# A change to a kernel

A Trainium2 kernel in Tile. Each change is traced through the code before it is run; then its result is given, and at the end why.

## The inputs

From the reference program:

~~~python
kernel_name = 'mk_flamingo_gated_d1_seqx_r2_7afba2'
~~~

The reference program's inputs, by name, type and shape:

~~~text
x: float32 [8, 512, 1024]
ctx_2048: float32 [8, 512, 1024]
mask_Bx1x2048_fk1: float32 [8, 1, 1024]
g_xattn: float32 [1]
g_ffn: float32 [1]
L0_xattn_Wq: float32 [512, 512]
L0_xattn_bq: float32 [512]
L0_xattn_Wk: float32 [512, 512]
L0_xattn_bk: float32 [512]
L0_xattn_Wv: float32 [512, 512]
L0_xattn_bv: float32 [512]
L0_ffn_input2: float32 [1024, 1024]
L0_ffn_scale: float32 []
L0_ffn_scale1: float32 []
~~~

## The kernel

This version passes the check below. Parts that the changes do not touch are left out, as marked.

~~~python
from contextlib import ExitStack
import concourse.bass as bass
import concourse.tile as tile
from concourse import mybir
from concourse.masks import make_identity
from concourse._compat import with_exitstack
F32 = mybir.dt.float32
FR = mybir.dt.float32r
BF = mybir.dt.bfloat16
I32 = mybir.dt.int32
AF = mybir.ActivationFunctionType
ALU = mybir.AluOpType
AX = mybir.AxisListType
PSUM = bass.MemoryType.PSUM
DRAM = bass.MemoryType.DRAM
NB, C, T, H, D = 8, 512, 1024, 16, 32
NG = 4
HG = 4
EPS = 1e-5
BIG = 1000.0
KS = 101
KM = 103
RND = 1.5 * 2.0 ** 20
QSUB = 2.0 ** -6
EARLY = (2, 1, 2, 1)
def n_early(b, g):
    return 0 if b == NB - 1 else EARLY[g]
def on_dve(n0, j, p):
    if n0 == 2:
        return j == 7
    if n0 == 1:
        return p == 1 and j in (4, 7)
    return j in (4, 7) or (p == 1 and j == 2)
@with_exitstack
def tile_gated_xattn_ffn(
    ctx: ExitStack,
    tc: tile.TileContext,
    x: bass.AP,
# ... lines 39 to 52 left out
):
    nc = tc.nc
    isq = 1.0 / (D ** 0.5)
    ET = mybir.EngineType
    ctx.enter_context(tc.manual_schedule(engines={ET.PE, ET.Activation, ET.DVE, ET.Pool}))
    const = ctx.enter_context(tc.tile_pool(name="const", bufs=1))
    dram = ctx.enter_context(tc.tile_pool(name="dram", bufs=1, space=DRAM))
    qhd = [dram.tile([C, T], F32, name=f"qh{b}") for b in range(NB)]
    qld = [dram.tile([C, T], F32, name=f"ql{b}") for b in range(NB)]
    khd = [dram.tile([C, T], F32, name=f"kh{b}") for b in range(NB)]
    kld = [dram.tile([C, T], F32, name=f"kl{b}") for b in range(NB)]
    vd = [dram.tile([T, C], F32, name=f"v{b}") for b in range(NB)]
    mqd = dram.tile([NB, 5, T], F32, name="mqd")
    mkd = dram.tile([NB, 7, T], F32, name="mkd")
    msd = [dram.tile([H, 2, T], F32, name=f"ms{b}") for b in range(NB)]
    rsd = [dram.tile([H, T], F32, name=f"rs{b}") for b in range(NB)]
    rid = [dram.tile([H, T], F32, name=f"ri{b}") for b in range(NB)]
    ident = const.tile([128, 128], F32, name="ident")
    make_identity(nc, ident)
    identb = const.tile([128, 128], BF, name="identb")
    nc.vector.tensor_copy(identb, ident)
    ones = const.tile([128, D], F32, name="ones")
    nc.vector.memset(ones, 1.0)
    nhalf = const.tile([128, 1], F32, name="nhalf")
    nc.vector.memset(nhalf, -0.5)
    def col(ap1, name):
        t = const.tile([128, 1], F32, name=name)
        nc.sync.dma_start(out=t, in_=ap1.partition_broadcast(128))
        return t
# ... lines 82 to 87 left out
    rsc = const.tile([128, 1], F32, name="rsc")
    nc.vector.reciprocal(rsc, sc)
    nc.vector.tensor_tensor(tf, tf, rsc, ALU.mult)
    rsc1 = const.tile([128, 1], F32, name="rsc1")
    nc.vector.reciprocal(rsc1, sc1)
    nc.vector.tensor_tensor(tf, tf, rsc1, ALU.mult)
    q2 = const.tile([128, T // 128, T], BF, name="q2")
    smc = const.tile([128, NB, T // 128], F32, name="smc")
    nc.sync.dma_start(out=smc, in_=mask.rearrange("b o (j p) -> p (b o) j", p=128))
    tm64 = const.tile([64, NB * 2, 32], F32, name="tm64")
# ... lines 98 to 102 left out
    nc.vector.tensor_scalar(tm64, tm64, tg[0:64], None, ALU.mult)
    def load_k(kt, b, h0, n):
        hs = khd[b][h0 * D:(h0 + n) * D, :].rearrange("(h d) t -> d h t", d=D)
        ls = kld[b][h0 * D:(h0 + n) * D, :].rearrange("(h d) t -> d h t", d=D)
        nc.sync.dma_start(out=kt[0:32, 0:n, :], in_=hs)
        nc.sync.dma_start(out=kt[32:64, 0:n, :], in_=hs)
        nc.sync.dma_start(out=kt[64:96, 0:n, :], in_=ls)
        nc.sync.dma_start(
            out=kt[96:103, 0:n, :], in_=mkd[b].unsqueeze(1).broadcast_to([7, n, T])
        )
    def load_q(qt, b, h0, n, t0, tn):
        hs = qhd[b][h0 * D:(h0 + n) * D, t0:t0 + tn].rearrange("(h d) t -> d h t", d=D)
        ls = qld[b][h0 * D:(h0 + n) * D, t0:t0 + tn].rearrange("(h d) t -> d h t", d=D)
        nc.sync.dma_start(out=qt[0:32, 0:n, :], in_=ls)
        nc.sync.dma_start(out=qt[32:64, 0:n, :], in_=hs)
        nc.sync.dma_start(out=qt[64:96, 0:n, :], in_=hs)
        nc.sync.dma_start(
            out=qt[96:101, 0:n, :],
            in_=mqd[b][:, t0:t0 + tn].unsqueeze(1).broadcast_to([5, n, tn]),
        )
    def quant0(y, t):
        nc.vector.tensor_scalar(
            t.bitcast(I32), y.bitcast(I32), 0x7F800000, None, ALU.bitwise_and
        )
        nc.vector.tensor_scalar(t, t, QSUB, RND, ALU.max, ALU.mult)
        nc.gpsimd.tensor_tensor(y, y, t, ALU.add)
    def quant1(y, t, q):
        nc.vector.tensor_tensor(q, y, t, ALU.subtract)
    with ExitStack() as actx:
        wp = actx.enter_context(tc.tile_pool(name="w", bufs=1))
        xraw = actx.enter_context(tc.tile_pool(name="xraw", bufs=2))
        craw = actx.enter_context(tc.tile_pool(name="craw", bufs=2))
        xcp = actx.enter_context(tc.tile_pool(name="xc", bufs=16))
        stg = actx.enter_context(tc.tile_pool(name="stg", bufs=2))
        tmp_ = actx.enter_context(tc.tile_pool(name="tmb", bufs=2))
        ekp = actx.enter_context(tc.tile_pool(name="ek", bufs=2))
        junk = actx.enter_context(tc.tile_pool(name="junk", bufs=2))
        sm = actx.enter_context(tc.tile_pool(name="sma", bufs=2))
        pp = actx.enter_context(tc.tile_pool(name="pp", bufs=3, space=PSUM))
        pq = actx.enter_context(tc.tile_pool(name="pq", bufs=2, space=PSUM))
# ... lines 143 to 147 left out
        def tm_load(b):
            t = tmp_.tile([128, T], F32, name="tmb")
            nc.sync.dma_start(out=t, in_=mask[b, 0].partition_broadcast(128))
            tmb[b] = t
        def prep_w(nm, w, s):
            hi = wp.tile([128, 4, C], FR, name=f"w{nm}h")
            lo = wp.tile([128, 4, C], FR, name=f"w{nm}l")
            for c in range(4):
                raw = stg.tile([128, C], F32, name="full")
# ... lines 157 to 164 left out
        def prep_bias(nm, bb, s):
            t = wp.tile([128, 4], F32, name=f"b{nm}c")
            nc.sync.dma_start(out=t, in_=bb.rearrange("(o p) -> p o", p=128))
            if s is not None:
                nc.vector.tensor_scalar(t, t, s, None, ALU.mult)
            bcol[nm] = t
        def px_load(b, c):
            xr = xraw.tile([128, T], F32, name="xr")
            nc.sync.dma_start(out=xr, in_=x[b, bass.ts(c, 128), :])
            xst[b, c] = [xr]
        def px1(b, c, h):
            if h == 0:
                xst[b, c].append(sm.tile([128, 2, 6], F32, name="bst"))
            xr, st = xst[b, c][0:2]
            nc.vector.bn_stats(st[:, h, :], xr[:, bass.ts(h, 512)])
        def px2(b, c):
            st = xst[b, c][1]
            mv = sm.tile([128, 2], F32, name="bmv")
            nc.vector.bn_aggr(mv, st.rearrange("p a b -> p (a b)"))
            w = sm.tile([128, 4], F32, name="bw")
# ... lines 185 to 195 left out
        def px3(b, c, h):
            xr, _, r, nb = xst[b, c]
            xs = xr[:, bass.ts(h, 512)]
            nc.scalar.activation(xs, xs, AF.Identity, bias=nb, scale=r)
        def px4(b, c, h):
            xs = xst[b, c][0][:, bass.ts(h, 512)]
            nc.gpsimd.tensor_tensor(xs, xs, tmb[b][:, bass.ts(h, 512)], ALU.mult)
        def px5(b, c, h):
            xs = xst[b, c][0][:, bass.ts(h, 512)]
            t = xcp.tile([128, 2, 512], FR, name="xc")
            nc.scalar.copy(t[:, 0, :], xs)
            xc["x", b, c, h] = t
        def px6(b, c, h):
            xs = xst[b, c][0][:, bass.ts(h, 512)]
            t = xc["x", b, c, h]
            nc.gpsimd.tensor_tensor(
                t[:, 1, :], xs, t[:, 0, :].bitcast(F32), ALU.subtract
            )
        cst = {}
        def pc1(b, c, h):
            cr = craw.tile([128, 512], F32, name="cr")
            nc.sync.dma_start(out=cr, in_=src[b, bass.ts(c, 128), bass.ts(h, 512)])
            cst[b, c, h] = cr
        def pc2(b, c, h):
            cr = cst[b, c, h]
            nc.gpsimd.tensor_tensor(cr, cr, tmb[b][:, bass.ts(h, 512)], ALU.mult)
        def pc3(b, c, h):
            t = xcp.tile([128, 2, 512], FR, name="xc")
            nc.scalar.copy(t[:, 0, :], cst[b, c, h])
            xc["c", b, c, h] = t
        def pc4(b, c, h):
            t = xc["c", b, c, h]
            nc.gpsimd.tensor_tensor(
                t[:, 1, :], cst[b, c, h], t[:, 0, :].bitcast(F32), ALU.subtract
            )
        def mask_rows():
            f = stg.tile([64, 4, 128], F32, name="full")
            m8 = f[:, 3, :]
            nc.sync.dma_start(out=m8, in_=mask.rearrange("b o (a c) -> (b o a) c", c=128))
            mr = ekp.tile([64, 12, 128], FR, name="ekt")
# ... lines 236 to 259 left out
        def q2a(k):
            w = ekp.tile([128, 2, T], F32, name="ekt")
            nc.sync.dma_start(out=w[:, 0, :], in_=in2[bass.ts(k, 128), :])
            nc.vector.tensor_scalar(w[:, 0, :], w[:, 0, :], sc1, None, ALU.mult)
            quant0(w[:, 0, :], w[:, 1, :])
            q2s[k] = w
        def q2b(k):
            quant1(q2s[k][:, 0, :], q2s[k][:, 1, :], q2[:, k, :])
        PASSES = ((0, 0), (0, 1), (1, 0))
        def chain_mm(ch, ps, n0, n1):
            kind, b, o, h = ch
            for n in range(n0, n1):
                wi, xi = PASSES[n // 4]
                c = n % 4
                if kind == "v":
                    lhsT = xc["c", b, c, h][:, xi, bass.ts(o, 128)]
                    rhs = wt["v"][wi][:, c, :]
                else:
                    lhsT = wt[kind][wi][:, c, bass.ts(o, 128)]
                    rhs = xc["x" if kind == "q" else "c", b, c, h][:, xi, :]
                nc.tensor.matmul(
                    out=ps, lhsT=lhsT, rhs=rhs, start=(n == 0), stop=(n == 11)
                )
        evs = {}
        def ev1(ch, ps):
            kind, b, o, h = ch
            full = stg.tile([128, 512], F32, name="full")
            evs[ch] = [full]
            if kind == "v":
                j = 4 * h + o
                nc.vector.scalar_tensor_tensor(
                    full, bvb, smc[:, b, j:j + 1], ps, ALU.mult, ALU.add
                )
                nc.sync.dma_start(out=vd[b][bass.ts(j, 128), :], in_=full)
            else:
                nc.vector.scalar_tensor_tensor(
                    full, tmb[b][:, bass.ts(h, 512)], bcol[kind][:, o:o + 1], ps,
                    ALU.mult, ALU.add,
                )
        def ev2(ch):
            hi = stg.tile([128, 512], FR, name="hi")
            nc.scalar.copy(hi, evs[ch][0])
            evs[ch].append(hi)
        def ev3(ch):
            kind, b, o, h = ch
            full, hi = evs.pop(ch)
            lo = stg.tile([128, 512], FR, name="lo")
            nc.gpsimd.tensor_tensor(lo, full, hi.bitcast(F32), ALU.subtract)
            dh, dl = (qhd, qld) if kind == "q" else (khd, kld)
            nc.sync.dma_start(
                out=dh[b][bass.ts(o, 128), bass.ts(h, 512)], in_=hi.bitcast(F32)
            )
            nc.sync.dma_start(
                out=dl[b][bass.ts(o, 128), bass.ts(h, 512)], in_=lo.bitcast(F32)
            )
        exq = []
        def early(b):
            ld, tiles = {}, []
            for g in range(NG):
                n = n_early(b, g)
                if n == 0:
                    continue
                box = {}
                def load(b=b, g=g, n=n, box=box):
                    kt = ekp.tile([KM, 2, T], F32, name="ekt")
                    load_k(kt, b, g * HG, n)
                    qt = ekp.tile([KS, 2, T], F32, name="eqt")
                    load_q(qt, b, g * HG, n, 0, T)
                    box["k"], box["q"] = kt, qt
                    box["st"] = sm.tile([128, 2, n, 8], F32, name="est")
                def tl(i, tt, b=b, g=g, n=n, box=box):
                    kt, qt, st = box["k"], box["q"], box["st"]
                    ps = pp.tile([128, T], F32, name="pp")
                    for h in range(2):
                        nc.tensor.matmul(
                            out=ps[:, bass.ts(h, 512)],
                            lhsT=qt[0:KS, i, bass.ts(tt, 128)].bitcast(FR),
                            rhs=kt[0:KS, i, bass.ts(h, 512)].bitcast(FR),
                            start=True,
                            stop=True,
                        )
                    nm = st[:, 0, i, tt:tt + 1]
                    nc.vector.tensor_reduce(nm, ps, AX.X, ALU.max, negate=True)
                    def ex():
                        jk = junk.tile([128, T], BF, name="jk")
                        nc.scalar.activation(
                            jk, ps, AF.Exp, bias=nm, accum_out=st[:, 1, i, tt:tt + 1]
                        )
                    exq.append(ex)
                def fin1(n=n, box=box):
                    st = box["st"]
                    tp = pp.tile([128, T], F32, name="pp")
                    for z in range(2):
                        nc.tensor.transpose(
                            tp[0:n * 8, bass.ts(z, 128)],
                            st[:, z].rearrange("p i t -> p (i t)"),
                            ident,
                        )
                    box["tp"] = tp
                def fin2(b=b, g=g, n=n, box=box):
                    tp, nr, h0 = box["tp"], n * 8, g * HG
                    me = sm.tile([16, 2, 128], FR, name="emh")
                    nc.vector.tensor_copy(me[0:nr, 0, :], tp[0:nr, 0:128])
                    nc.vector.tensor_tensor(
                        me[0:nr, 1, :], tp[0:nr, 0:128], me[0:nr, 0, :].bitcast(F32), ALU.subtract
                    )
                    rr = sm.tile([16, 128], F32, name="err")
                    nc.vector.tensor_copy(rr[0:nr], tp[0:nr, 128:256])
                    for i in range(n):
                        nc.sync.dma_start(
                            out=msd[b][h0 + i].rearrange("z (a c) -> a z c", c=128),
                            in_=me[bass.ts(i, 8)].bitcast(F32),
                        )
                    nc.sync.dma_start(
                        out=rsd[b][h0:h0 + n, :].rearrange("h (a c) -> (h a) c", c=128),
                        in_=rr[0:nr],
                    )
                k0 = len(tiles)
                ld.setdefault(max(0, k0 - 12), []).append(load)
                for i in range(n):
                    for tt in range(8):
                        tiles.append((lambda i=i, tt=tt, tl=tl: tl(i, tt), None))
                tiles[-1] = (tiles[-1][0], (fin1, fin2))
            return ld, tiles
        todo = {}
        def at(i, fn, *a):
            todo.setdefault(i, []).append((fn, a))
        def run(i):
            for fn, a in todo.pop(i, ()):
                fn(*a)
# ... lines 390 to 394 left out
        for c in range(4):
# ... lines 396 to 400 left out
            for f in (px3, px4, px5, px6):
                f(0, c, 0)
                f(0, c, 1)
        prep_w("k", wkT, None)
        prep_bias("k", bk, None)
        prep_w("v", wvT, None)
        bvb = wp.tile([128, C], F32, name="bvb")
        nc.sync.dma_start(out=bvb, in_=bv.partition_broadcast(128))
# ... lines 409 to 411 left out
        NSUB = 72
        for b in range(NB):
# ... lines 414 to 418 left out
            if b + 1 < NB:
                at(z + 6, tm_load, b + 1)
                for c in range(4):
                    y = z + 16 + 8 * c
# ... lines 423 to 435 left out
        for b in range(NB):
            chains = [("q", b, o, h) for h in range(2) for o in range(4)]
            for h in range(2):
                chains += [("k", b, o, h) for o in range(4)]
                chains += [("v", b, o, h) for o in range(4)]
            ld, tiles = early(b - 1) if b > 0 else ({}, [])
            nx = 0
            for f in ld.pop(0, ()):
                f()
            for i, ch in enumerate(chains):
                ps = pq.tile([128, 512], F32, name="pq")
                for k in range(3):
                    sub = b * NSUB + 3 * i + k
                    chain_mm(ch, ps, 4 * k, 4 * k + 4)
                    want = -(-(3 * i + k + 1) * len(tiles) // NSUB)
                    new = None
                    if nx < want:
                        for f in ld.pop(nx, ()):
                            f()
                        tiles[nx][0]()
                        at(sub + 1, exq.pop())
                        if tiles[nx][1] is not None:
                            f1, f2 = tiles[nx][1]
                            at(sub + 5, f1)
                            at(sub + 6, f2)
                        nx += 1
                    run(sub)
                at(sub + 1, ev1, ch, ps)
                if ch[0] != "v":
                    at(sub + 2, ev2, ch)
                    at(sub + 3, ev3, ch)
        for i in range(NB * NSUB, NB * NSUB + 12):
            run(i)
    kp = ctx.enter_context(tc.tile_pool(name="kst", bufs=2))
    qp_ = ctx.enter_context(tc.tile_pool(name="qst", bufs=3))
    vp = ctx.enter_context(tc.tile_pool(name="vp", bufs=9))
    pt = ctx.enter_context(tc.tile_pool(name="pt", bufs=8))
    ap_ = ctx.enter_context(tc.tile_pool(name="acc", bufs=2))
    tp_ = ctx.enter_context(tc.tile_pool(name="tail", bufs=1))
    xp = ctx.enter_context(tc.tile_pool(name="xp", bufs=2))
    op_ = ctx.enter_context(tc.tile_pool(name="ob", bufs=2))
    smb = ctx.enter_context(tc.tile_pool(name="smb", bufs=4))
    p_pre = ctx.enter_context(tc.tile_pool(name="p_pre", bufs=2, space=PSUM))
    p_qk = ctx.enter_context(tc.tile_pool(name="p_qk", bufs=2, space=PSUM))
    p_av = ctx.enter_context(tc.tile_pool(name="p_av", bufs=1, space=PSUM))
    p_m = ctx.enter_context(tc.tile_pool(name="p_m", bufs=1, space=PSUM))
    units = [(b, g, hf) for b in range(NB) for g in range(NG) for hf in range(2)]
    NU = len(units)
    NS = 8 * NU
    ktile = {}
    qtile = {}
    vt = {}
    xt = {}
    sched = {}
    def at(s, pos, fn):
        sched.setdefault((s, pos), []).append(fn)
    def run(s, pos):
        for fn in sched.pop((s, pos), ()):
            fn()
    def load_unit(u):
        b, g, hf = units[u]
        if hf == 0:
            kt = kp.tile([KM, HG, T], F32, name="kt")
            load_k(kt, b, g * HG, HG)
            ktile[b, g] = kt
        qt = qp_.tile([KM, HG, 512], F32, name="qt")
        load_q(qt, b, g * HG, HG, hf * 512, 512)
        n = n_early(b, g)
        if n:
            nc.sync.dma_start(
                out=qt[101:103, 0:n, :],
                in_=msd[b][g * HG:g * HG + n, :, bass.ts(hf, 512)].rearrange(
                    "h r t -> r h t"
                ),
            )
        qtile[u] = qt
    def load_x(b, g):
        t = xp.tile([128, T], F32, name="xt")
        nc.sync.dma_start(out=t, in_=x[b, bass.ts(g, 128), :])
        xt[b, g] = t
    def load_v(b, j):
        t = vp.tile([128, C], F32, name="vt")
        nc.sync.dma_start(out=t, in_=vd[b][bass.ts(j, 128), :])
        vt[b, j] = t
    def pre_atoms(u):
        b, g, hf = units[u]
        n0 = n_early(b, g)
        n = HG - n0
        box = {}
        def one(i, tt, sh):
            if "mx" not in box:
                box["mx"] = smb.tile([128, n, 4, 2], F32, name="mx")
            ps = p_pre.tile([128, 512], F32, name="ps_pre")
            nc.tensor.matmul(
                out=ps,
                lhsT=qtile[u][0:KS, n0 + i, bass.ts(tt, 128)].bitcast(FR),
                rhs=ktile[b, g][0:KS, n0 + i, bass.ts(sh, 512)].bitcast(FR),
                start=True,
                stop=True,
            )
            nc.vector.tensor_reduce(
                box["mx"][:, i, tt, sh:sh + 1], ps, AX.X, ALU.max
            )
        def fin0():
            nm = smb.tile([128, n, 4], F32, name="nm")
            nc.vector.tensor_reduce(nm, box["mx"], AX.X, ALU.max, negate=True)
            box["nm"] = nm
        def fin1():
            nr = n * 4
            tp = p_pre.tile([128, 512], F32, name="ps_pre")
            nc.tensor.transpose(
                tp[0:nr, 0:128], box["nm"].rearrange("p i t -> p (i t)"), ident
            )
            mh = smb.tile([16, 2, 128], FR, name="mh")
            nc.vector.tensor_copy(mh[0:nr, 0, :], tp[0:nr, 0:128])
            nc.vector.tensor_tensor(
                mh[0:nr, 1, :], tp[0:nr, 0:128], mh[0:nr, 0, :].bitcast(F32), ALU.subtract
            )
            for i in range(n):
                h = g * HG + n0 + i
                nc.sync.dma_start(
                    out=msd[b][h, :, bass.ts(hf, 512)].rearrange("z (a c) -> a z c", c=128),
                    in_=mh[bass.ts(i, 4)].bitcast(F32),
                )
            nc.sync.dma_start(
                out=qtile[u][101:103, n0:HG, :],
                in_=msd[b][g * HG + n0:(g + 1) * HG, :, bass.ts(hf, 512)].rearrange(
                    "h r t -> r h t"
                ),
            )
        atoms = [
            lambda i=i, tt=tt, sh=sh: one(i, tt, sh)
            for i in range(n) for tt in range(4) for sh in range(2)
        ]
        return atoms, fin0, fin1
    tails = {}
    bst = {}
    avs_ = {}
    accs = {}
    rcs = {}
    def av_out(u):
        t = op_.tile([128, 512], F32, name="av_sb")
        nc.scalar.copy(t, avs_[u])
        avs_[u] = t
    def sums0(u):
        b, g, hf = units[u]
        n0 = n_early(b, g)
        ps = p_m.tile([128, 512], F32, name="ps_m")
        for i in range(n0, HG):
            nc.tensor.matmul(
                out=ps[bass.ts(i, D), :],
                lhsT=ones,
                rhs=accs[u][:, i - n0, :],
                start=True,
                stop=True,
            )
        rcs[u] = ps
    def sums1(u):
        b, g, hf = units[u]
        n0 = n_early(b, g)
        hs = bass.ts(hf, 512)
        t = op_.tile([128, 512], F32, name="sm_sb")
        for lo, hi in (((0, 4),) if n0 == 0 else ((1, 2), (2, 4)) if n0 == 1 else ((2, 4),)):
            nc.scalar.copy(t[lo * D:hi * D, :], rcs[u][lo * D:hi * D, :])
        for i in range(n0, HG):
            nc.sync.dma_start(
                out=rsd[b][g * HG + i:g * HG + i + 1, hs], in_=t[i * D:i * D + 1, :]
            )
        r = smb.tile([64, 32], F32, name="r64")
        nc.sync.dma_start(
            out=r,
            in_=rsd[b][g * HG:(g + 1) * HG, hs].rearrange("h (a c) -> h a c", c=32),
        )
        rcs[u] = r
    def sums2(u):
        b, g, hf = units[u]
        r = rcs[u]
        nc.vector.reciprocal(r, r)
        nc.vector.tensor_tensor(r, r, tm64[:, 2 * b + hf, :], ALU.mult)
        nc.sync.dma_start(
            out=rid[b][g * HG:(g + 1) * HG, bass.ts(hf, 512)].rearrange(
                "h (a c) -> h a c", c=32
            ),
            in_=r,
        )
        rec = op_.tile([128, 512], F32, name="rec")
        for i in range(HG):
            nc.sync.dma_start(
                out=rec[bass.ts(i, D), :],
                in_=rid[b][g * HG + i, bass.ts(hf, 512)].partition_broadcast(D),
            )
        rcs[u] = rec
    def resid0(u):
        t = avs_[u]
        nc.vector.tensor_tensor(t, t, rcs[u], ALU.mult)
    def resid1(u):
        b, g, hf = units[u]
        xs = xt[b, g][:, bass.ts(hf, 512)]
        nc.vector.tensor_tensor(xs, xs, avs_[u], ALU.add)
    def stat(u):
        b, g, hf = units[u]
        if hf == 0:
            bst[b, g] = smb.tile([128, 2, 6], F32, name="st2")
        nc.vector.bn_stats(bst[b, g][:, hf, :], xt[b, g][:, bass.ts(hf, 512)])
    def ln2a(b, g):
        mv = smb.tile([128, 2], F32, name="mv2")
        nc.vector.bn_aggr(mv, bst[b, g].rearrange("p a b -> p (a b)"))
        w = smb.tile([128, 3], F32, name="w2")
        ve, r, u = (w[:, i:i + 1] for i in range(3))
        e = nc.gpsimd
        e.tensor_scalar(ve, mv[:, 1:2], EPS, None, ALU.add)
        e.tensor_tensor(r, ve, nhalf, ALU.pow)
        e.tensor_tensor(u, r, r, ALU.mult)
        e.tensor_tensor(u, u, ve, ALU.mult)
        e.tensor_scalar(u, u, -0.5, 1.5, ALU.mult, ALU.add)
        e.tensor_tensor(r, r, u, ALU.mult)
        e.tensor_tensor(r, r, sc, ALU.mult)
        tails[b, g] = [mv, r]
    def ln2b(b, g):
        mv, r = tails[b, g]
        y = tp_.tile([128, T], F32, name="y")
        nc.vector.tensor_scalar(y, xt[b, g], mv[:, 0:1], r, ALU.subtract, ALU.mult)
        tails[b, g] = [y]
    def ln2q(b, g, z):
        if z == 0:
            tails[b, g].append(tp_.tile([128, T], F32, name="yt"))
        y, t = tails[b, g]
        if z == 0:
            nc.vector.tensor_scalar(
                t.bitcast(I32), y.bitcast(I32), 0x7F800000, None, ALU.bitwise_and
            )
        elif z == 1:
            nc.vector.tensor_scalar(t, t, QSUB, RND, ALU.max, ALU.mult)
        else:
            nc.gpsimd.tensor_tensor(y, y, t, ALU.add)
    def ln2c(b, g):
        q1 = tp_.tile([128, T], BF, name="q1")
        quant1(*tails[b, g], q1)
        tails[b, g] = q1
    def trq(b, g, k0):
        q1 = tails[b, g][0] if k0 else tails[b, g]
        if k0 == 0:
            tails[b, g] = (q1, p_m.tile([128, T], BF, name="ps_m"))
        ps = tails[b, g][1]
        for k in range(k0, k0 + 4):
            nc.tensor.transpose(ps[:, bass.ts(k, 128)], q1[:, bass.ts(k, 128)], identb)
    def trc(b, g):
        q1T = tp_.tile([128, 8, 128], BF, name="q1T")
        nc.scalar.copy(q1T.rearrange("p a b -> p (a b)"), tails[b, g][1])
        tails[b, g] = [q1T, None]
    def ffn(b, g, nh, k0):
        if k0 == 0:
            tails[b, g][1] = p_m.tile([128, 512], F32, name="ps_m")
        q1T, ps = tails[b, g]
        for k in range(k0, k0 + 2):
            nc.tensor.matmul(
                out=ps,
                lhsT=q1T[:, k, :],
                rhs=q2[:, k, bass.ts(nh, 512)],
                start=(k == 0),
                stop=(k == 7),
            )
    def fin(b, g, nh):
        o = op_.tile([128, 512], F32, name="o")
        nc.vector.scalar_tensor_tensor(
            o, tails[b, g][1], tf, xt[b, g][:, bass.ts(nh, 512)], ALU.mult, ALU.add
        )
        nc.sync.dma_start(out=out[b, bass.ts(g, 128), bass.ts(nh, 512)], in_=o)
    load_unit(0)
    load_unit(1)
    load_x(0, 0)
    for j in range(8):
        load_v(0, j)
    for u in range(NU):
        b, g, hf = units[u]
        s0 = 8 * u
        e = s0 + 7
        atoms, f0, f1 = pre_atoms(u)
        if u == 0:
            for a in atoms:
                a()
            f0()
            f1()
        else:
            base = s0 - 12 if u > 1 else s0 - 8
            cnt = s0 - 4 - base
            for i, a in enumerate(atoms):
                k = i * cnt * 3 // len(atoms)
                at(base + k // 3, 1 + k % 3, a)
            at(base + cnt, 1, f0)
            at(base + cnt, 3, f1)
        if u + 2 < NU:
            at(s0, 0, lambda u=u: load_unit(u + 2))
        if hf == 0:
            at(s0 + 9, 0, lambda b=b, g=g: load_x(b, g))
        for d, pos, f in (
            (1, 4, av_out), (2, 3, sums0), (3, 2, sums1), (6, 1, sums2),
            (9, 1, resid0), (9, 2, resid1), (10, 1, stat),
        ):
            at(e + d, pos, lambda f=f, u=u: f(u))
        if hf == 1:
            p = (b, g)
            at(e + 10, 3, lambda p=p: ln2a(*p))
            at(e + 12, 1, lambda p=p: ln2b(*p))
            at(e + 12, 2, lambda p=p: ln2q(*p, 0))
            at(e + 12, 3, lambda p=p: ln2q(*p, 1))
            at(e + 12, 4, lambda p=p: ln2q(*p, 2))
            at(e + 14, 3, lambda p=p: ln2c(*p))
            at(e + 15, 2, lambda p=p: trq(*p, 0))
            at(e + 15, 3, lambda p=p: trq(*p, 4))
            at(e + 16, 1, lambda p=p: trc(*p))
            for nh in range(2):
                for k in range(4):
                    q = 3 * (e + 16) + 2 + 6 * nh + k
                    if nh == 1:
                        q += 9
                    at(q // 3, 1 + q % 3, lambda p=p, nh=nh, k=k: ffn(*p, nh, 2 * k))
                q = 3 * (e + 16) + 7 + 6 * nh + (9 if nh else 0)
                at(q // 3, 1 + q % 3, lambda p=p, nh=nh: fin(*p, nh))
    pend = None
    for s in range(NS + 32):
        u, j = divmod(s, 8)
        live = s < NS
        run(s, 0)
        new = None
        if live:
            b, g, hf = units[u]
            n0 = n_early(b, g)
            if j == 0:
                accs[u] = ap_.tile([128, HG - n0, 512], F32, name="acc")
                first = {}
            pts = []
        for p in range(2):
            if live:
                ps = p_qk.tile([128, 2, 512], F32, name="ps_qk")
                for i in range(2):
                    h = 2 * p + i
                    nc.tensor.matmul(
                        out=ps[:, i, :],
                        lhsT=ktile[b, g][0:KM, h, bass.ts(j, 128)].bitcast(FR),
                        rhs=qtile[u][0:KM, h, :].bitcast(FR),
                        start=True,
                        stop=True,
                    )
                P = pt.tile([128, 2, 512], F32, name="P")
                nc.scalar.activation(P, ps, AF.Exp)
                pts.append(P)
            run(s, 1 + p)
        def adds(j, pts, n0, acc, first):
            for p in range(2):
                lo = max(n0, 2 * p)
                hi = 2 * p + 2
                if lo >= hi:
                    continue
                dst = acc[:, lo - n0:hi - n0, :]
                sl = pts[p][:, lo - 2 * p:hi - 2 * p, :]
                if j == 0:
                    first[p] = sl
                    continue
                a = first[p] if j == 1 else dst
                e = nc.vector if on_dve(n0, j, p) else nc.gpsimd
                e.tensor_tensor(dst, a, sl, ALU.add)
        def av(j, pts, u, b, g):
            if j == 0:
                avs_[u] = p_av.tile([128, 512], F32, name="ps_av")
            for h in range(HG):
                nc.tensor.matmul(
                    out=avs_[u][bass.ts(h, D), :],
                    lhsT=vt[b, j][:, bass.ds((g * HG + h) * D, D)],
                    rhs=pts[h // 2][:, h % 2, :],
                    start=(j == 0),
                    stop=(j == 7),
                )
        if pend is not None:
            av(*pend[0])
            adds(*pend[1])
        pend = ((j, pts, u, b, g), (j, pts, n0, accs[u], first)) if live else None
        run(s, 3)
        run(s, 4)
        if live and g == NG - 1 and hf == 1 and b + 1 < NB and j > 0:
            load_v(b + 1, j - 1)
        if live and g == 0 and hf == 0 and b > 0 and j == 0:
            load_v(b, 7)
_INS = [
# ... lines 820 to 823 left out
_OUTS = [((8, 512, 1024), "float32")]
def kernel(**inputs):
# ... lines 826 to 832 left out
    for name in _INS:
        a = _np.asarray(inputs[name])
        if name in ("L0_xattn_Wq", "L0_xattn_Wk", "L0_xattn_Wv"):
            a = a.T
        a = _np.ascontiguousarray(a.reshape(1) if a.ndim == 0 else a)
        arrays[f"in_{name}_dram"] = a
        args.append(nc.dram_tensor(f"in_{name}_dram", a.shape, _mybir.dt.from_np(a.dtype), kind="ExternalInput").ap())
    for i, (shape, dtype) in enumerate(_OUTS):
        dt = _mybir.dt.from_np(_np.dtype(dtype))
        args.append(nc.dram_tensor(f"out_{i}_dram", shape, dt, kind="ExternalOutput").ap())
    with _tile.TileContext(nc) as tc:
        tile_gated_xattn_ffn(tc, *args)
    r = _run(nc, [arrays], core_ids=[0])
    got = tuple(r.results[0][f"out_{i}_dram"] for i in range(len(_OUTS)))
    return got[0]
~~~

## The check

Each version is built for the chip and then run in the instruction-level simulator with its race detector on. The run must end, and the outputs must be finite and agree with the reference within bounds. A version can fail by a data race, a semaphore race, a deadlock, NaN or inf, wrong values, a read of memory that it has not written, or a refusal by the build. The simulator fills memory that was never written with NaN and refuses most reads of bytes that still belong to an earlier tile. Tile gives a tile its slot at its first write; tiles of one tag take their slots in the order in which the code first writes them, while other ready work may be reordered; a deadlock over slots is found when the kernel is built.

## Change 1, to the kernel above

~~~diff
--- before.py
+++ after.py
@@ -22,15 +22,15 @@
 KM = 103
 RND = 1.5 * 2.0 ** 20
 QSUB = 2.0 ** -6
-EARLY = (2, 1, 2, 1)
-def n_early(b, g):
-    return 0 if b == NB - 1 else EARLY[g]
-def on_dve(n0, j, p):
-    if n0 == 2:
-        return j == 7
-    if n0 == 1:
-        return p == 1 and j in (4, 7)
-    return j in (4, 7) or (p == 1 and j == 2)
+EARLY = (4, 2, 0, 0)
+def early_tiles(b, i):
+    return 0 if b == NB - 1 else EARLY[i]
+def late_heads(b):
+    return [i for i in range(HG) if early_tiles(b, i) < 4]
+def add_on_dve(b, j, p):
+    if b == NB - 1:
+        return j in (1, 2) or (p == 0 and j == 3)
+    return p == 1 and j in (1, 2)
 @with_exitstack
 def tile_gated_xattn_ffn(
     ctx: ExitStack,
@@ -315,19 +315,24 @@
         exq = []
         def early(b):
             ld, tiles = {}, []
+            heads = [i for i in range(HG) if early_tiles(b, i) > 0]
+            cols = [
+                (i, 4 * hf + t)
+                for i in heads for hf in range(2) for t in range(early_tiles(b, i))
+            ]
+            nr = len(cols)
             for g in range(NG):
-                n = n_early(b, g)
-                if n == 0:
+                if nr == 0:
                     continue
                 box = {}
-                def load(b=b, g=g, n=n, box=box):
+                def load(g=g, box=box):
                     kt = ekp.tile([KM, 2, T], F32, name="ekt")
-                    load_k(kt, b, g * HG, n)
+                    load_k(kt, b, g * HG, len(heads))
                     qt = ekp.tile([KS, 2, T], F32, name="eqt")
-                    load_q(qt, b, g * HG, n, 0, T)
+                    load_q(qt, b, g * HG, len(heads), 0, T)
                     box["k"], box["q"] = kt, qt
-                    box["st"] = sm.tile([128, 2, n, 8], F32, name="est")
-                def tl(i, tt, b=b, g=g, n=n, box=box):
+                    box["st"] = sm.tile([128, 2, nr], F32, name="est")
+                def tl(n, i, tt, box=box):
                     kt, qt, st = box["k"], box["q"], box["st"]
                     ps = pp.tile([128, T], F32, name="pp")
                     for h in range(2):
@@ -338,47 +343,48 @@
                             start=True,
                             stop=True,
                         )
-                    nm = st[:, 0, i, tt:tt + 1]
+                    nm = st[:, 0, n:n + 1]
                     nc.vector.tensor_reduce(nm, ps, AX.X, ALU.max, negate=True)
                     def ex():
                         jk = junk.tile([128, T], BF, name="jk")
                         nc.scalar.activation(
-                            jk, ps, AF.Exp, bias=nm, accum_out=st[:, 1, i, tt:tt + 1]
+                            jk, ps, AF.Exp, bias=nm, accum_out=st[:, 1, n:n + 1]
                         )
                     exq.append(ex)
-                def fin1(n=n, box=box):
-                    st = box["st"]
+                def fin1(box=box):
                     tp = pp.tile([128, T], F32, name="pp")
                     for z in range(2):
                         nc.tensor.transpose(
-                            tp[0:n * 8, bass.ts(z, 128)],
-                            st[:, z].rearrange("p i t -> p (i t)"),
-                            ident,
+                            tp[0:nr, bass.ts(z, 128)], box["st"][:, z, :], ident
                         )
                     box["tp"] = tp
-                def fin2(b=b, g=g, n=n, box=box):
-                    tp, nr, h0 = box["tp"], n * 8, g * HG
-                    me = sm.tile([16, 2, 128], FR, name="emh")
+                def fin2(g=g, box=box):
+                    tp = box["tp"]
+                    me = sm.tile([16, 3, 128], FR, name="emh")
                     nc.vector.tensor_copy(me[0:nr, 0, :], tp[0:nr, 0:128])
                     nc.vector.tensor_tensor(
                         me[0:nr, 1, :], tp[0:nr, 0:128], me[0:nr, 0, :].bitcast(F32), ALU.subtract
                     )
-                    rr = sm.tile([16, 128], F32, name="err")
-                    nc.vector.tensor_copy(rr[0:nr], tp[0:nr, 128:256])
-                    for i in range(n):
-                        nc.sync.dma_start(
-                            out=msd[b][h0 + i].rearrange("z (a c) -> a z c", c=128),
-                            in_=me[bass.ts(i, 8)].bitcast(F32),
-                        )
-                    nc.sync.dma_start(
-                        out=rsd[b][h0:h0 + n, :].rearrange("h (a c) -> (h a) c", c=128),
-                        in_=rr[0:nr],
-                    )
-                k0 = len(tiles)
-                ld.setdefault(max(0, k0 - 12), []).append(load)
-                for i in range(n):
-                    for tt in range(8):
-                        tiles.append((lambda i=i, tt=tt, tl=tl: tl(i, tt), None))
+                    me = me.bitcast(F32)
+                    nc.vector.tensor_copy(me[0:nr, 2, :], tp[0:nr, 128:256])
+                    r = 0
+                    for i in heads:
+                        h = g * HG + i
+                        n = early_tiles(b, i)
+                        for hf in range(2):
+                            t = slice(512 * hf, 512 * hf + 128 * n)
+                            nc.sync.dma_start(
+                                out=msd[b][h, :, t].rearrange("z (a c) -> a z c", c=128),
+                                in_=me[r:r + n, 0:2, :],
+                            )
+                            nc.sync.dma_start(
+                                out=rsd[b][h, t].rearrange("(a c) -> a c", c=128),
+                                in_=me[r:r + n, 2, :],
+                            )
+                            r += n
+                ld.setdefault(max(0, len(tiles) - nr + 2), []).append(load)
+                for n, (i, tt) in enumerate(cols):
+                    tiles.append((lambda n=n, i=i, tt=tt, tl=tl: tl(n, i, tt), None))
                 tiles[-1] = (tiles[-1][0], (fin1, fin2))
             return ld, tiles
         todo = {}
@@ -419,7 +425,7 @@
             if b + 1 < NB:
                 at(z + 6, tm_load, b + 1)
                 for c in range(4):
-                    y = z + 16 + 8 * c
+                    y = z + 16 + 10 * c
                     at(y - 8, px_load, b + 1, c)
                     for h in range(2):
                         for d, f in ((0, px1), (6, px3), (8, px4), (11, px5), (13, px6)):
@@ -474,7 +480,7 @@
     tp_ = ctx.enter_context(tc.tile_pool(name="tail", bufs=1))
     xp = ctx.enter_context(tc.tile_pool(name="xp", bufs=2))
     op_ = ctx.enter_context(tc.tile_pool(name="ob", bufs=2))
-    smb = ctx.enter_context(tc.tile_pool(name="smb", bufs=4))
+    smb = ctx.enter_context(tc.tile_pool(name="smb", bufs=3))
     p_pre = ctx.enter_context(tc.tile_pool(name="p_pre", bufs=2, space=PSUM))
     p_qk = ctx.enter_context(tc.tile_pool(name="p_qk", bufs=2, space=PSUM))
     p_av = ctx.enter_context(tc.tile_pool(name="p_av", bufs=1, space=PSUM))
@@ -500,14 +506,6 @@
             ktile[b, g] = kt
         qt = qp_.tile([KM, HG, 512], F32, name="qt")
         load_q(qt, b, g * HG, HG, hf * 512, 512)
-        n = n_early(b, g)
-        if n:
-            nc.sync.dma_start(
-                out=qt[101:103, 0:n, :],
-                in_=msd[b][g * HG:g * HG + n, :, bass.ts(hf, 512)].rearrange(
-                    "h r t -> r h t"
-                ),
-            )
         qtile[u] = qt
     def load_x(b, g):
         t = xp.tile([128, T], F32, name="xt")
@@ -519,55 +517,58 @@
         vt[b, j] = t
     def pre_atoms(u):
         b, g, hf = units[u]
-        n0 = n_early(b, g)
-        n = HG - n0
+        late = late_heads(b)
+        cols = [(i, t) for i in late for t in range(early_tiles(b, i), 4)]
+        nr = len(cols)
         box = {}
-        def one(i, tt, sh):
+        def one(n, i, tt, sh):
             if "mx" not in box:
-                box["mx"] = smb.tile([128, n, 4, 2], F32, name="mx")
+                box["mx"] = smb.tile([128, nr, 2], F32, name="mx")
             ps = p_pre.tile([128, 512], F32, name="ps_pre")
             nc.tensor.matmul(
                 out=ps,
-                lhsT=qtile[u][0:KS, n0 + i, bass.ts(tt, 128)].bitcast(FR),
-                rhs=ktile[b, g][0:KS, n0 + i, bass.ts(sh, 512)].bitcast(FR),
+                lhsT=qtile[u][0:KS, i, bass.ts(tt, 128)].bitcast(FR),
+                rhs=ktile[b, g][0:KS, i, bass.ts(sh, 512)].bitcast(FR),
                 start=True,
                 stop=True,
             )
-            nc.vector.tensor_reduce(
-                box["mx"][:, i, tt, sh:sh + 1], ps, AX.X, ALU.max
-            )
+            nc.vector.tensor_reduce(box["mx"][:, n, sh:sh + 1], ps, AX.X, ALU.max)
         def fin0():
-            nm = smb.tile([128, n, 4], F32, name="nm")
+            nm = smb.tile([128, nr], F32, name="nm")
             nc.vector.tensor_reduce(nm, box["mx"], AX.X, ALU.max, negate=True)
             box["nm"] = nm
         def fin1():
-            nr = n * 4
             tp = p_pre.tile([128, 512], F32, name="ps_pre")
-            nc.tensor.transpose(
-                tp[0:nr, 0:128], box["nm"].rearrange("p i t -> p (i t)"), ident
-            )
+            nc.tensor.transpose(tp[0:nr, 0:128], box["nm"], ident)
+            box["tp"] = tp
+        def fin2():
+            tp = box["tp"]
             mh = smb.tile([16, 2, 128], FR, name="mh")
             nc.vector.tensor_copy(mh[0:nr, 0, :], tp[0:nr, 0:128])
             nc.vector.tensor_tensor(
                 mh[0:nr, 1, :], tp[0:nr, 0:128], mh[0:nr, 0, :].bitcast(F32), ALU.subtract
             )
-            for i in range(n):
-                h = g * HG + n0 + i
+            r = 0
+            for i in late:
+                n = 4 - early_tiles(b, i)
                 nc.sync.dma_start(
-                    out=msd[b][h, :, bass.ts(hf, 512)].rearrange("z (a c) -> a z c", c=128),
-                    in_=mh[bass.ts(i, 4)].bitcast(F32),
+                    out=msd[b][g * HG + i, :, 512 * (hf + 1) - 128 * n:512 * (hf + 1)].rearrange(
+                        "z (a c) -> a z c", c=128
+                    ),
+                    in_=mh[r:r + n].bitcast(F32),
                 )
+                r += n
             nc.sync.dma_start(
-                out=qtile[u][101:103, n0:HG, :],
-                in_=msd[b][g * HG + n0:(g + 1) * HG, :, bass.ts(hf, 512)].rearrange(
+                out=qtile[u][101:103, :, :],
+                in_=msd[b][g * HG:(g + 1) * HG, :, bass.ts(hf, 512)].rearrange(
                     "h r t -> r h t"
                 ),
             )
         atoms = [
-            lambda i=i, tt=tt, sh=sh: one(i, tt, sh)
-            for i in range(n) for tt in range(4) for sh in range(2)
+            lambda n=n, i=i, tt=tt, sh=sh: one(n, i, tt, sh)
+            for n, (i, tt) in enumerate(cols) for sh in range(2)
         ]
-        return atoms, fin0, fin1
+        return atoms, fin0, fin1, fin2
     tails = {}
     bst = {}
     avs_ = {}
@@ -579,28 +580,35 @@
         avs_[u] = t
     def sums0(u):
         b, g, hf = units[u]
-        n0 = n_early(b, g)
         ps = p_m.tile([128, 512], F32, name="ps_m")
-        for i in range(n0, HG):
+        for i in late_heads(b):
+            c0 = 128 * early_tiles(b, i)
             nc.tensor.matmul(
-                out=ps[bass.ts(i, D), :],
+                out=ps[bass.ts(i, D), c0:],
                 lhsT=ones,
-                rhs=accs[u][:, i - n0, :],
+                rhs=accs[u][:, i, c0:],
                 start=True,
                 stop=True,
             )
         rcs[u] = ps
     def sums1(u):
         b, g, hf = units[u]
-        n0 = n_early(b, g)
+        t = op_.tile([128, 512], F32, name="sm_sb")
+        late = late_heads(b)
+        if len(late) == HG:
+            nc.scalar.copy(t, rcs[u])
+        else:
+            c0 = 128 * early_tiles(b, 1)
+            nc.scalar.copy(t[D:2 * D, c0:], rcs[u][D:2 * D, c0:])
+            nc.scalar.copy(t[2 * D:, :], rcs[u][2 * D:, :])
+        for i in late:
+            c0 = 128 * early_tiles(b, i)
+            h = g * HG + i
+            nc.sync.dma_start(
+                out=rsd[b][h:h + 1, 512 * hf + c0:512 * (hf + 1)],
+                in_=t[i * D:i * D + 1, c0:],
+            )
         hs = bass.ts(hf, 512)
-        t = op_.tile([128, 512], F32, name="sm_sb")
-        for lo, hi in (((0, 4),) if n0 == 0 else ((1, 2), (2, 4)) if n0 == 1 else ((2, 4),)):
-            nc.scalar.copy(t[lo * D:hi * D, :], rcs[u][lo * D:hi * D, :])
-        for i in range(n0, HG):
-            nc.sync.dma_start(
-                out=rsd[b][g * HG + i:g * HG + i + 1, hs], in_=t[i * D:i * D + 1, :]
-            )
         r = smb.tile([64, 32], F32, name="r64")
         nc.sync.dma_start(
             out=r,
@@ -710,12 +718,13 @@
         b, g, hf = units[u]
         s0 = 8 * u
         e = s0 + 7
-        atoms, f0, f1 = pre_atoms(u)
+        atoms, f0, f1, f2 = pre_atoms(u)
         if u == 0:
             for a in atoms:
                 a()
             f0()
             f1()
+            f2()
         else:
             base = s0 - 12 if u > 1 else s0 - 8
             cnt = s0 - 4 - base
@@ -724,34 +733,31 @@
                 at(base + k // 3, 1 + k % 3, a)
             at(base + cnt, 1, f0)
             at(base + cnt, 3, f1)
+            at(base + cnt + 1, 1, f2)
         if u + 2 < NU:
             at(s0, 0, lambda u=u: load_unit(u + 2))
         if hf == 0:
-            at(s0 + 9, 0, lambda b=b, g=g: load_x(b, g))
+            at(s0 + 12, 0, lambda b=b, g=g: load_x(b, g))
         for d, pos, f in (
-            (1, 4, av_out), (2, 3, sums0), (3, 2, sums1), (6, 1, sums2),
-            (9, 1, resid0), (9, 2, resid1), (10, 1, stat),
+            (1, 4, av_out), (4, 3, sums0), (5, 2, sums1), (8, 4, sums2),
+            (12, 1, resid0), (12, 3, resid1), (13, 2, stat),
         ):
             at(e + d, pos, lambda f=f, u=u: f(u))
         if hf == 1:
             p = (b, g)
-            at(e + 10, 3, lambda p=p: ln2a(*p))
-            at(e + 12, 1, lambda p=p: ln2b(*p))
-            at(e + 12, 2, lambda p=p: ln2q(*p, 0))
-            at(e + 12, 3, lambda p=p: ln2q(*p, 1))
-            at(e + 12, 4, lambda p=p: ln2q(*p, 2))
-            at(e + 14, 3, lambda p=p: ln2c(*p))
-            at(e + 15, 2, lambda p=p: trq(*p, 0))
-            at(e + 15, 3, lambda p=p: trq(*p, 4))
-            at(e + 16, 1, lambda p=p: trc(*p))
-            for nh in range(2):
+            at(e + 13, 4, lambda p=p: ln2a(*p))
+            at(e + 15, 1, lambda p=p: ln2b(*p))
+            at(e + 15, 3, lambda p=p: ln2q(*p, 0))
+            at(e + 16, 2, lambda p=p: ln2q(*p, 1))
+            at(e + 16, 4, lambda p=p: ln2q(*p, 2))
+            at(e + 19, 2, lambda p=p: ln2c(*p))
+            at(e + 21, 3, lambda p=p: trq(*p, 0))
+            at(e + 22, 1, lambda p=p: trq(*p, 4))
+            at(e + 22, 3, lambda p=p: trc(*p))
+            for nh, q in ((0, 3 * (e + 23)), (1, 3 * (e + 24) + 2)):
                 for k in range(4):
-                    q = 3 * (e + 16) + 2 + 6 * nh + k
-                    if nh == 1:
-                        q += 9
-                    at(q // 3, 1 + q % 3, lambda p=p, nh=nh, k=k: ffn(*p, nh, 2 * k))
-                q = 3 * (e + 16) + 7 + 6 * nh + (9 if nh else 0)
-                at(q // 3, 1 + q % 3, lambda p=p, nh=nh: fin(*p, nh))
+                    at((q + k) // 3, 1 + (q + k) % 3, lambda p=p, nh=nh, k=k: ffn(*p, nh, 2 * k))
+                at((q + 4) // 3, 1 + (q + 4) % 3, lambda p=p, nh=nh: fin(*p, nh))
     pend = None
     for s in range(NS + 32):
         u, j = divmod(s, 8)
@@ -760,9 +766,8 @@
         new = None
         if live:
             b, g, hf = units[u]
-            n0 = n_early(b, g)
             if j == 0:
-                accs[u] = ap_.tile([128, HG - n0, 512], F32, name="acc")
+                accs[u] = ap_.tile([128, HG, 512], F32, name="acc")
                 first = {}
             pts = []
         for p in range(2):
@@ -781,19 +786,20 @@
                 nc.scalar.activation(P, ps, AF.Exp)
                 pts.append(P)
             run(s, 1 + p)
-        def adds(j, pts, n0, acc, first):
+        def adds(j, pts, b, acc, first):
             for p in range(2):
-                lo = max(n0, 2 * p)
-                hi = 2 * p + 2
-                if lo >= hi:
+                late = [i for i in (2 * p, 2 * p + 1) if early_tiles(b, i) < 4]
+                if not late:
                     continue
-                dst = acc[:, lo - n0:hi - n0, :]
-                sl = pts[p][:, lo - 2 * p:hi - 2 * p, :]
+                lo, hi = late[0], 2 * p + 2
+                c0 = 128 * max(early_tiles(b, i) for i in late)
+                dst = acc[:, lo:hi, c0:]
+                sl = pts[p][:, lo - 2 * p:hi - 2 * p, c0:]
                 if j == 0:
                     first[p] = sl
                     continue
                 a = first[p] if j == 1 else dst
-                e = nc.vector if on_dve(n0, j, p) else nc.gpsimd
+                e = nc.vector if add_on_dve(b, j, p) else nc.gpsimd
                 e.tensor_tensor(dst, a, sl, ALU.add)
         def av(j, pts, u, b, g):
             if j == 0:
@@ -809,7 +815,7 @@
         if pend is not None:
             av(*pend[0])
             adds(*pend[1])
-        pend = ((j, pts, u, b, g), (j, pts, n0, accs[u], first)) if live else None
+        pend = ((j, pts, u, b, g), (j, pts, b, accs[u], first)) if live else None
         run(s, 3)
         run(s, 4)
         if live and g == NG - 1 and hf == 1 and b + 1 < NB and j > 0:
~~~

### Trace

1. Hunks in order.
- Constants: `EARLY` now counts row tiles per half for each head, (4, 2, 0, 0). `early_tiles`, `late_heads` and `add_on_dve` replace `n_early` and `on_dve`.
- `early`: `cols`, `nr`; `est` becomes [128, 2, nr]; `emh` becomes [16, 3, 128] and `err` goes; `msd`/`rsd` stores and load keys change.
- `px` spacing goes from 8 to 10; `smb` goes from 4 to 3 buffers.
- `load_unit` loses its fill of rows 101:103; `pre_atoms` gains `fin2`, and `ps_pre` is read there.
- `sums0`, `sums1`, `acc`, `adds` work on column slices.
- The phase B calendar moves: `p_m`, `op_`, `tp_`, `xp` lifetimes.

2. Early columns. For b < 7, `heads` is [0, 1]. `cols` holds head 0 tiles 0..3 and 4..7, then head 1 tiles 0, 1, 4, 5, so nr = 12 and four groups give 48 tiles. The old count was (2+1+2+1)*8 = 48, so the pacing by `NSUB` is unchanged. In `fin2` r runs 0, 4, 8, 10 with column starts 0, 512, 0, 512 and lengths 512, 512, 256, 256. Rows and columns agree with `cols`. Shapes are [n, 2, 128] on both sides for `msd` and [n, 128] for `rsd`. These odd partition starts are on DMAs only; the engine writes start at partition 0.

3. Does `me = me.bitcast(F32)` break the third row? The row is written after the rebind by `tensor_copy(me[0:nr, 2, :], tp[0:nr, 128:256])`, and only the DMAs read it. All 12 columns of both halves of `est` are written by the reduce and by `accum_out` before `fin1`, which comes five subs after the last tile. No unwritten column reaches the transpose.

4. Early slots. Load keys are 0, 2, 14, 26. Group g loads at tile 12(g-1)+2, and group g-2 ended at tile 12(g-1)-1, so both `ekt` and `eqt` find a free slot. Across batches, tile 47 falls on sub 70 and the next batch's key-2 load comes after it. Last tiles 11, 23, 35, 47 are odd, as 15, 23, 39, 47 were. At `fin1` the live `pp` tiles are at most two scores plus `tp`. At the following tile the older score's `ex` has already run, so three slots suffice.

5. Does the spacing of 10 starve `xraw` or `xcp`? The load for c is traced at z+8+10c, and `px6` of c-2 has base z+9+10c. The overlap shrinks from 5 subs to 1, and that load is only a DMA waiting on earlier data. x tiles now take `xcp` slots later, so the cumulative demand never exceeds the former one. The last chunk has base z+46+13 = z+59 against its use at z+72. The per-half offsets are left out, as is `px2`; nothing printed brings them into conflict.

6. Who writes rows 101:103 of `qt` now? `fin2` copies all four heads from `msd`. Head 0 comes wholly from `early`, head 1's first 256 columns of each half also. The late stores write `512 * (hf + 1) - 128 * n` onward: 256 for head 1, all 512 for heads 2 and 3. Late `cols` has 2+4+4 = 10 rows, and r = 0, 2, 6 matches. Batch 7 has 16 rows, exactly the height of `mh`. `fin2` is at s0-3, before the first score matmul at s0; unit 0 calls `f2()` directly. Every byte has a writer.

7. `ps_pre` with two slots: `tp` is written at (s0-4, 3) and read at (s0-3, 1). Unit u was registered first, so `fin1(u)` comes before the next unit's atom at its position. Between them comes the next unit's atom with k = 2: i = 2 of 20, or i = 3 of 32, one atom either way. It uses the other slot and its reduce follows at once. `fin2(u)` at (s0-3, 1) also comes before a further atom. No cycle forms.

8. `p_m` with one slot, relative to e of an hf = 1 unit. `sums0`/`sums1` hold (4,3) to (5,2) and repeat every 8, so (20,3) to (21,2) and (28,3) onward. `trq` starts at (21,3), after the release, and `trc` reads at (22,3). `ffn` for nh = 0 holds (23,1) to `fin` at (24,2); nh = 1 holds (24,3) to `fin` at (26,1). All intervals are disjoint and in program order.

9. Other lifetimes. `av_sb` lives e+1 to e+12 and its third user comes at e+17. `rec` lives e+8 to e+12. `y` and `yt` end at e+19 and are rewritten at e+31. `q1` ends at (22,1), and `q1T` at (25,3). `xt` is loaded at e0+5, ends at e0+34, and the second next load is at e0+37. Three `smb` buffers cover `r64`, `st2`, `mv2` and `w2`. The last event, NS-1+26, lies within NS+32.

10. Slices of `acc`. For b < 7, p = 0 gives lo = 1, c0 = 256; p = 1 gives lo = 2, c0 = 0. `first[p]` is the same slice of the j = 0 tile, so j = 1 writes before j = 2 reads. `sums0` reads `accs[u][:, i, c0:]`, only columns that were written, and at e+4 after the last add at e+1. Is an unwritten PSUM column copied in `sums1`? It copies 32:64 from column 256 and 64:128 whole, exactly what the matmuls wrote with `start=True`. Starts at 32 and 64 suit those spans. `rsd` is then complete: head 0 early, head 1 split at 256, heads 2 and 3 late.

11. Engines. Adds on `nc.gpsimd` touch SBUF only, as the Trainium skill's PSUM page requires; PSUM copies sit on ScalarE and VectorE. `acc` was already four heads wide for batch 7 and shares one tag, so it does not grow. `emh` plus `err` took 1024+512 bytes and the new `emh` takes 1536.

12. Cross-engine adds to one `dst` and the partial stores to `msd` and `rsd` are ordered by Tile's tracked dependences on those tiles. No fault was found. The riskiest new access is the read of all four heads of `msd` into rows 101:103; it is closed by the complementary column ranges in the two `fin2` functions. The forecast is a pass, with the left-out scheduling lines as the remaining doubt.

Verdict before the run: it passes the check (chance of passing: 87 in 100).

### Result

The version passed the check.

## Why change 1 passed

A near version deadlocked:

~~~text
DeadlockException: Deadlock detected!
Tile xt_9525 (needed by I-9526, InstDMACopy from kernel.py::512) is waiting for a slot of tag 'xt' (without tag= or offset=, a tile's tag is its name) of pool 'xp' (bufs=2); all of that tag's slots are held by xt_8537, xt_9004.
Tile vt_10020 (needed by I-10021, InstDMACopy from kernel.py::516) is waiting for a slot of tag 'vt' (without tag= or offset=, a tile's tag is its name) of pool 'vp' (bufs=9); all of that tag's slots are held by vt_8109, vt_8111, vt_8113, vt_8115, vt_8117, vt_8119, vt_8121, vt_8123, vt_9993.
[cut]
~~~

From that version to this one:

~~~diff
--- before.py
+++ after.py
@@ -752,8 +752,8 @@
             at(e + 16, 4, lambda p=p: ln2q(*p, 2))
             at(e + 19, 2, lambda p=p: ln2c(*p))
-            at(e + 20, 2, lambda p=p: trq(*p, 0))
-            at(e + 20, 3, lambda p=p: trq(*p, 4))
-            at(e + 21, 1, lambda p=p: trc(*p))
-            for nh, q in ((0, 3 * (e + 21) + 2), (1, 3 * (e + 23) + 1)):
+            at(e + 21, 3, lambda p=p: trq(*p, 0))
+            at(e + 22, 1, lambda p=p: trq(*p, 4))
+            at(e + 22, 3, lambda p=p: trc(*p))
+            for nh, q in ((0, 3 * (e + 23)), (1, 3 * (e + 24) + 2)):
                 for k in range(4):
                     at((q + k) // 3, 1 + (q + k) % 3, lambda p=p, nh=nh, k=k: ffn(*p, nh, 2 * k))
~~~

The resource that decides is the single `ps_m` slot: `p_m` has `bufs=1`. `sums0`, `trq` and `ffn` all write `ps_m` tiles. For an hf = 1 unit ending at e, the `sums0` of the unit two later falls at (e+20, 3).

In the near version `trq` stood at (e+20, 2) and (e+20, 3), with `trc` at (e+21, 1). Unit u registered first, so PE meets `trq(*p, 4)`, then that `sums0`. Its matmul needs the slot that only `trc` frees. `trc` sits on ScalarE behind `nc.scalar.activation(P, ps, AF.Exp)` of step e+21, p = 0. That exp needs score matmuls that PE holds behind `sums0`. This closes a cycle, if `tc.manual_schedule` keeps each engine in written order, as its name and the result suggest.

The message names only `xt` and `vt`, with more cut. They are likely downstream: `fin` and `av` stop, so those slots are never freed. The differing lines move only `trq`, `trc` and `ffn`/`fin`.

Here `at(e + 21, 3, lambda p=p: trq(*p, 0))` follows `sums1` at (e+21, 2), which reads the slot out. `trc` at (e+22, 3), `fin` at (e+24, 2) and (e+26, 1) finish before `sums0` at (e+28, 3). The rule comes from the code and from the two runs; the printed part of the message shows a deadlock over slots but does not name `ps_m`.

The trace in hindsight. Step 8 decided it: `sums0`/`sums1` at (20,3) to (21,2), `trq` at (21,3), `ffn`/`fin` to (26,1), all disjoint. It showed the order on the slot but did not trace the PE to ScalarE cycle that an overlap would close. The pass settles the pacing doubts of steps 4, 5 and 7 for the simulator. Step 5 rested in part on left-out lines: the per-half offsets and `px2`. Step 12's tracked ordering for `msd` and `rsd` is consistent with the pass; a run on a chip is not run.

To carry over. When a calendar of hand-placed steps shares a one-slot PSUM tag, list every holder's first write and last read by (step, position), including units two later. Then check that no new first write is queued on PE before a release that waits behind later PE work.
